# Attention phase: PSUM banks redistributed between the score and output tiles, with the tensor-engine and scalar-engine schedule re-timed to match

A Trainium2 kernel in raw Bass, reviewed for correctness before it was run.

## The reference

~~~python
import numpy as np
import jax
import jax.numpy as jnp
def _softmax(x, axis=-1):
    return jax.nn.softmax(x, axis=axis)
def _gelu(x):
    return jax.nn.gelu(x, approximate=True)
def _silu(x):
    return jax.nn.silu(x)
def _sigmoid(x):
    return jax.nn.sigmoid(x)
def _layernorm(x, axis=-1, eps=1e-05):
    m = jnp.mean(x, axis=axis, keepdims=True)
    v = jnp.var(x, axis=axis, keepdims=True)
    return (x - m) / jnp.sqrt(v + eps)
def _scatter_add(tgt, idx, src, axis=0):
    return tgt.at[idx].add(src)
def _segment_sum(src, seg, n):
    return jax.ops.segment_sum(src, seg, n)
kernel_name = 'mk_decoder_preln_d1_seqx_r4_5d173c'
def setup_inputs(seed: int=0):
    np.random.seed(seed)
    _w = jnp.asarray
    def _rec_inputs():
        import jax
        import jax.numpy as jnp
        _rk = jax.random.key(seed)
        x = 7.22e-05 + 1 * jax.random.normal(jax.random.fold_in(_rk, 1), (8, 512, 256), jnp.float32)
        _lenS = 512 - jax.random.randint(jax.random.fold_in(_rk, 7), (8,), 0, max(1, 512 // 4) + 1, jnp.int32)
        _lenS2 = 64 - jax.random.randint(jax.random.fold_in(_rk, 8), (8,), 0, max(1, 64 // 4) + 1, jnp.int32)
        _ctx_1024P = jax.random.normal(jax.random.fold_in(_rk, 11), (8, 16, 256), jnp.float32)
        _ctx_1024c = jax.random.dirichlet(jax.random.fold_in(_rk, 511), 0.3 * jnp.ones((16,), jnp.float32), (8, 64))
        _ctx_1024t = jnp.einsum('bsk,bkd->bsd', _ctx_1024c, _ctx_1024P)
        _ctx_1024t = _ctx_1024t * jax.lax.rsqrt(jnp.mean(jnp.square(_ctx_1024t)) + 1e-12) * 0.953939
        ctx_1024 = 4.13588e-05 + 0.999923 * (_ctx_1024t + 0.3 * jax.random.normal(jax.random.fold_in(_rk, 611), (8, 64, 256), jnp.float32))
        return (x, ctx_1024)
    x, ctx_1024 = _rec_inputs()
    def _L0_attn_setup():
        import jax, jax.numpy as jnp
        import numpy as np
        B, S, E = (4, 512, 256)
        H, KVH = (16, 4)
        D = E // H
        QL, KVL = (64, 32)
        ROPE_BASE = 10000.0
        def _rope(x):
            d = x.shape[-1]
            inv_freq = 1.0 / ROPE_BASE ** (jnp.arange(0, d, 2, dtype=jnp.float32) / d)
            t = jnp.arange(x.shape[1], dtype=jnp.float32)
            freqs = jnp.outer(t, inv_freq)
            cos = jnp.cos(freqs)[None, :, None, :].astype(x.dtype)
            sin = jnp.sin(freqs)[None, :, None, :].astype(x.dtype)
            x1, x2 = (x[..., ::2], x[..., 1::2])
            r1 = x1 * cos - x2 * sin
            r2 = x1 * sin + x2 * cos
            return jnp.stack([r1, r2], axis=-1).reshape(x.shape)
        key = jax.random.key(seed)
        ks = jax.random.split(key, 7)
        s = 0.02
        return {'x': jax.random.normal(ks[0], (B, S, E), dtype=jnp.float32), 'Wqa': jax.random.normal(ks[1], (E, QL), dtype=jnp.float32) * s, 'Wqb': jax.random.normal(ks[2], (QL, E), dtype=jnp.float32) * s, 'Wkva': jax.random.normal(ks[3], (E, KVL), dtype=jnp.float32) * s, 'Wkvb': jax.random.normal(ks[4], (KVL, KVH * D * 2), dtype=jnp.float32) * s, 'Wout': jax.random.normal(ks[5], (E, E), dtype=jnp.float32) * s, 'bout': jax.random.normal(ks[6], (E,), dtype=jnp.float32) * s}
    _L0_attn_all = _L0_attn_setup()
    _L0_attn_in = {k: v for k, v in _L0_attn_all.items() if k in ('Wqa', 'Wqb', 'Wkva', 'Wkvb', 'Wout', 'bout')}
    del _L0_attn_all
    def _L0_xattn_setup():
        import jax, jax.numpy as jnp
        import numpy as np
        DIM = 256
        HEADS = 16
        DIM_HEAD = 64
        INNER = HEADS * DIM_HEAD
        MLP = 1024
        EPS = 1e-05
        def _layernorm(x, g, b):
            mu = jnp.mean(x, axis=-1, keepdims=True)
            var = jnp.mean(jnp.square(x - mu), axis=-1, keepdims=True)
            return (x - mu) * jax.lax.rsqrt(var + EPS) * g + b
        def _l2norm(x):
            n = jnp.sqrt(jnp.sum(jnp.square(x), axis=-1, keepdims=True))
            return x / jnp.maximum(n, 1e-12)
        def _split_heads(x, B, N):
            return x.reshape(B, N, HEADS, DIM_HEAD).transpose(0, 2, 1, 3)
        key = jax.random.key(seed)
        ks = jax.random.split(key, 16)
        B, N = (4, 512)
        s = 0.02
        return {'Q': jax.random.normal(ks[0], (B, N, DIM), jnp.float32), 'K': jax.random.normal(ks[1], (B, N, DIM), jnp.float32), 'V': jax.random.normal(ks[2], (B, N, DIM), jnp.float32), 'wq': jax.random.normal(ks[3], (DIM, INNER), jnp.float32) * s, 'wk': jax.random.normal(ks[4], (DIM, INNER), jnp.float32) * s, 'wv': jax.random.normal(ks[5], (DIM, INNER), jnp.float32) * s, 'wo': jax.random.normal(ks[6], (INNER, DIM), jnp.float32) * s, 'bo': jnp.zeros((DIM,), jnp.float32), 'w1': jax.random.normal(ks[7], (DIM, MLP), jnp.float32) * s, 'b1': jnp.zeros((MLP,), jnp.float32), 'w2': jax.random.normal(ks[8], (MLP, DIM), jnp.float32) * s, 'b2': jnp.zeros((DIM,), jnp.float32), 'ln1_g': jnp.ones((DIM,), jnp.float32), 'ln1_b': jnp.zeros((DIM,), jnp.float32), 'ln2_g': jnp.ones((DIM,), jnp.float32), 'ln2_b': jnp.zeros((DIM,), jnp.float32)}
    _L0_xattn_all = _L0_xattn_setup()
    _L0_xattn_in = {k: v for k, v in _L0_xattn_all.items() if k in ('wq', 'wk', 'wv', 'wo', 'bo', 'w1', 'b1', 'w2', 'b2', 'ln1_g', 'ln1_b', 'ln2_g', 'ln2_b')}
    del _L0_xattn_all
    def _L0_ffn_setup():
        import jax, jax.numpy as jnp
        import numpy as np
        EMB = 256
        FF = 4 * EMB
        def _ternary(w):
            scale = jnp.maximum(jnp.mean(jnp.abs(w)), 1e-08)
            w_t = jnp.clip(jnp.round(w / scale), -1.0, 1.0)
            return w + jax.lax.stop_gradient(w_t - w)
        key = jax.random.key(seed)
        kx, k1, k2, kb1, kb2 = jax.random.split(key, 5)
        x = jax.random.normal(kx, (4, 512, EMB), dtype=jnp.float32)
        lim1 = 1.0 / np.sqrt(EMB)
        lim2 = 1.0 / np.sqrt(FF)
        W1 = jax.random.uniform(k1, (FF, EMB), jnp.float32, -lim1, lim1)
        b1 = jax.random.uniform(kb1, (FF,), jnp.float32, -lim1, lim1)
        W2 = jax.random.uniform(k2, (EMB, FF), jnp.float32, -lim2, lim2)
        b2 = jax.random.uniform(kb2, (EMB,), jnp.float32, -lim2, lim2)
        return {'x': x, 'W1': W1, 'b1': b1, 'W2': W2, 'b2': b2}
    _L0_ffn_all = _L0_ffn_setup()
    _L0_ffn_in = {k: v for k, v in _L0_ffn_all.items() if k in ('W1', 'b1', 'W2', 'b2')}
    del _L0_ffn_all
    return {'x': x, 'ctx_1024': ctx_1024, 'L0_attn_Wqa': _L0_attn_in['Wqa'], 'L0_attn_Wqb': _L0_attn_in['Wqb'], 'L0_attn_Wkva': _L0_attn_in['Wkva'], 'L0_attn_Wkvb': _L0_attn_in['Wkvb'], 'L0_attn_Wout': _L0_attn_in['Wout'], 'L0_attn_bout': _L0_attn_in['bout'], 'L0_xattn_wq': _L0_xattn_in['wq'], 'L0_xattn_wk': _L0_xattn_in['wk'], 'L0_xattn_wv': _L0_xattn_in['wv'], 'L0_xattn_wo': _L0_xattn_in['wo'], 'L0_xattn_bo': _L0_xattn_in['bo'], 'L0_xattn_w1': _L0_xattn_in['w1'], 'L0_xattn_b1': _L0_xattn_in['b1'], 'L0_xattn_w2': _L0_xattn_in['w2'], 'L0_xattn_b2': _L0_xattn_in['b2'], 'L0_xattn_ln1_g': _L0_xattn_in['ln1_g'], 'L0_xattn_ln1_b': _L0_xattn_in['ln1_b'], 'L0_xattn_ln2_g': _L0_xattn_in['ln2_g'], 'L0_xattn_ln2_b': _L0_xattn_in['ln2_b'], 'L0_ffn_W1': _L0_ffn_in['W1'], 'L0_ffn_b1': _L0_ffn_in['b1'], 'L0_ffn_W2': _L0_ffn_in['W2'], 'L0_ffn_b2': _L0_ffn_in['b2']}
def reference(x, ctx_1024, L0_attn_Wqa, L0_attn_Wqb, L0_attn_Wkva, L0_attn_Wkvb, L0_attn_Wout, L0_attn_bout, L0_xattn_wq, L0_xattn_wk, L0_xattn_wv, L0_xattn_wo, L0_xattn_bo, L0_xattn_w1, L0_xattn_b1, L0_xattn_w2, L0_xattn_b2, L0_xattn_ln1_g, L0_xattn_ln1_b, L0_xattn_ln2_g, L0_xattn_ln2_b, L0_ffn_W1, L0_ffn_b1, L0_ffn_W2, L0_ffn_b2):
    import jax
    import jax.numpy as jnp
    def _L0_attn_ref(x, Wqa, Wqb, Wkva, Wkvb, Wout, bout):
        import jax, jax.numpy as jnp
        import numpy as np
        B, S, E = (4, 512, 256)
        H, KVH = (16, 4)
        D = E // H
        QL, KVL = (64, 32)
        ROPE_BASE = 10000.0
        def _rope(x):
            d = x.shape[-1]
            inv_freq = 1.0 / ROPE_BASE ** (jnp.arange(0, d, 2, dtype=jnp.float32) / d)
            t = jnp.arange(x.shape[1], dtype=jnp.float32)
            freqs = jnp.outer(t, inv_freq)
            cos = jnp.cos(freqs)[None, :, None, :].astype(x.dtype)
            sin = jnp.sin(freqs)[None, :, None, :].astype(x.dtype)
            x1, x2 = (x[..., ::2], x[..., 1::2])
            r1 = x1 * cos - x2 * sin
            r2 = x1 * sin + x2 * cos
            return jnp.stack([r1, r2], axis=-1).reshape(x.shape)
        b, s, _ = x.shape
        scale = D ** (-0.5)
        q = (x @ Wqa @ Wqb).reshape(b, s, H, D)
        kv = (x @ Wkva @ Wkvb).reshape(b, s, KVH, D, 2)
        k, v = (kv[..., 0], kv[..., 1])
        q = _rope(q)
        k = _rope(k)
        g = H // KVH
        k = jnp.repeat(k, g, axis=2)
        v = jnp.repeat(v, g, axis=2)
        scores = jnp.einsum('bqhd,bkhd->bhqk', q, k) * scale
        causal = jnp.triu(jnp.ones((s, s), dtype=bool), k=1)
        scores = jnp.where(causal[None, None], -jnp.inf, scores)
        w = jax.nn.softmax(scores, axis=-1)
        out = jnp.einsum('bhqk,bkhd->bqhd', w, v).reshape(b, s, E)
        return out @ Wout + bout
    def _L0_xattn_ref(Q, K, V, wq, wk, wv, wo, bo, w1, b1, w2, b2, ln1_g, ln1_b, ln2_g, ln2_b):
        import jax, jax.numpy as jnp
        import numpy as np
        DIM = 256
        HEADS = 16
        DIM_HEAD = 64
        INNER = HEADS * DIM_HEAD
        MLP = 1024
        EPS = 1e-05
        def _layernorm(x, g, b):
            mu = jnp.mean(x, axis=-1, keepdims=True)
            var = jnp.mean(jnp.square(x - mu), axis=-1, keepdims=True)
            return (x - mu) * jax.lax.rsqrt(var + EPS) * g + b
        def _l2norm(x):
            n = jnp.sqrt(jnp.sum(jnp.square(x), axis=-1, keepdims=True))
            return x / jnp.maximum(n, 1e-12)
        def _split_heads(x, B, N):
            return x.reshape(B, N, HEADS, DIM_HEAD).transpose(0, 2, 1, 3)
        B, Nq, _ = Q.shape
        Nk = K.shape[1]
        Qn = _layernorm(Q, ln1_g, ln1_b)
        Kn = _layernorm(K, ln1_g, ln1_b)
        Vn = _layernorm(V, ln1_g, ln1_b)
        q = _split_heads(Qn @ wq, B, Nq)
        k = _split_heads(Kn @ wk, B, Nk)
        v = _split_heads(Vn @ wv, B, Nk)
        qn = _l2norm(q)
        kn = _l2norm(k)
        attn = jnp.einsum('bhqd,bhkd->bhqk', qn, kn)
        out = jnp.einsum('bhqk,bhkd->bhqd', attn, v)
        out = out.transpose(0, 2, 1, 3).reshape(B, Nq, INNER)
        x = Q + out @ wo + bo
        xn = _layernorm(x, ln2_g, ln2_b)
        h = jax.nn.gelu(xn @ w1 + b1, approximate=False)
        return x + h @ w2 + b2
    def _L0_ffn_ref(x, W1, b1, W2, b2):
        import jax, jax.numpy as jnp
        import numpy as np
        EMB = 256
        FF = 4 * EMB
        def _ternary(w):
            scale = jnp.maximum(jnp.mean(jnp.abs(w)), 1e-08)
            w_t = jnp.clip(jnp.round(w / scale), -1.0, 1.0)
            return w + jax.lax.stop_gradient(w_t - w)
        h = jnp.einsum('bsd,fd->bsf', x, _ternary(W1)) + b1
        h = jax.nn.gelu(h, approximate=False)
        out = jnp.einsum('bsf,df->bsd', h, _ternary(W2)) + b2
        return out
    x = x + _L0_attn_ref(_layernorm(x, axis=-1), L0_attn_Wqa, L0_attn_Wqb, L0_attn_Wkva, L0_attn_Wkvb, L0_attn_Wout, L0_attn_bout)
    x = x + _L0_xattn_ref(_layernorm(x, axis=-1), ctx_1024, ctx_1024, L0_xattn_wq, L0_xattn_wk, L0_xattn_wv, L0_xattn_wo, L0_xattn_bo, L0_xattn_w1, L0_xattn_b1, L0_xattn_w2, L0_xattn_b2, L0_xattn_ln1_g, L0_xattn_ln1_b, L0_xattn_ln2_g, L0_xattn_ln2_b)
    x = x + _L0_ffn_ref(_layernorm(x, axis=-1), L0_ffn_W1, L0_ffn_b1, L0_ffn_W2, L0_ffn_b2)
    return x
_drawn_inputs = setup_inputs
def setup_inputs(seed=0):
    import zlib
    import numpy as np
    out = dict(_drawn_inputs(seed))
    spreads = {'L0_xattn_bo': (0.0, 0.533),
     'L0_xattn_b1': (0.0, 0.557),
     'L0_xattn_b2': (0.0, 0.551),
     'L0_xattn_ln1_g': (1.0, 0.2),
     'L0_xattn_ln1_b': (0.0, 0.367),
     'L0_xattn_ln2_g': (1.0, 0.6),
     'L0_xattn_ln2_b': (0.0, 2.0)}
    factors = {'L0_attn_Wqa': 8.0,
     'L0_attn_Wqb': 8.0,
     'L0_attn_Wkva': 8.0,
     'L0_attn_Wkvb': 8.0,
     'L0_attn_Wout': 8.0,
     'L0_attn_bout': 15.154,
     'L0_ffn_b1': 22.701,
     'L0_ffn_b2': 64.0}
    for name, (base, spread) in spreads.items():
        noise = np.random.default_rng([zlib.crc32(name.encode()), seed]).standard_normal(out[name].shape)
        drawn = base * np.exp(spread * noise) if base else spread * noise
        out[name] = jnp.asarray(drawn.astype(out[name].dtype))
    for name, factor in factors.items():
        out[name] = (out[name] * factor).astype(out[name].dtype)
    return out
~~~

## The kernel before

This version passed the check below.

Parts that the change does not touch are left out, as marked.

~~~python
from contextlib import ExitStack
import numpy as np
import concourse.bass as bass
from concourse import mybir
F32 = mybir.dt.float32
F32R = mybir.dt.float32r
BF16 = mybir.dt.bfloat16
ALU = mybir.AluOpType
ACT = mybir.ActivationFunctionType
AX_X = mybir.AxisListType.X
P = 128
B = 8
S = 512
TT = S // P
E = 256
C = E // P
H = 16
KVH = 4
G = H // KVH
D = E // H
QL = 64
KVL = 32
R = QL + KVL
XH = 16
XD = 64
XI = XH * XD
XT = XI // P
CTX = 64
FT = 1024 // P
EPS = 1e-5
ROPE_BASE = 10000.0
SCALE = float(D) ** -0.5
MASKED = -3.0e38
PAIRS = [(0, 0), (0, 1), (0, 2), (1, 0), (1, 1), (2, 0)]
PARTS = 3
SROWS = len(PAIRS) * D
MROWS = 3
SPLIT = 512
def rope_tables():
# ... lines 40 to 45 left out
    return np.stack([np.tile(cos, (n, 1)), np.tile(sin, (n, 1))]).astype(np.float32)
# ... lines 47 to 59 left out
def project_phase(nc, a, scr):
    with ExitStack() as ctx:
        def sb(name, shape, dt):
            return ctx.enter_context(nc.sbuf_tensor("p1_" + name, shape, dt))
        def ps(name, shape):
            return ctx.enter_context(nc.psum_tensor("p1_" + name, shape, F32))
        def sem(name):
            return ctx.enter_context(nc.semaphore("p1_" + name))
        UNITS = 3
        RING = 2 * UNITS
        T0_AT = 3
        NOUT = (6 * 16, 6 * 16, 3 * 16)
        KW = KVH * D
# ... lines 73 to 75 left out
        wq_swap = sb("wq_swap", [R, E], F32)
        wkv = sb("wkv", [R, KVH, D, 2], F32)
        wk = sb("wk", [R, KW], F32)
        wk_swap = sb("wk_swap", [R, KW], F32)
# ... lines 80 to 98 left out
        part = [sb(f"part{i}", [P, RING, S], BF16) for i in range(3)]
        v = sb("v", [P, 2, KVH, TT, 2 * D], F32)
        psT = [ps(f"psT{c}", [P, S]) for c in range(C)]
        psL = ps("psL", [P, S])
        psX = [ps(f"psX{i}", [P, S]) for i in range(2)]
        psR = [ps(f"psR{i}", [P, S]) for i in range(2)]
        psV = ps("psV", [P, TT, KVH, D])
        low_bank = (psL, psT[0])
        zeroed = sem("zeroed")
# ... lines 108 to 188 left out
        def _(dve):
# ... lines 190 to 198 left out
            nc.vector.tensor_copy(s2[:, :, 1], q2[:, :, 0])
            for g in range(KVH):
                cols = slice(g * D, (g + 1) * D)
                src = wkv[:, g, :, 0].rearrange("r (n two) -> r n two", two=2)
# ... lines 203 to 209 left out
            dve.sem_inc(dve_step, -1)
            at = 0
            for src, n in ((wq, E), (wq_swap, E), (wk, KW), (wk_swap, KW)):
                nc.vector.tensor_copy(wh[:, at:at + n], src[:, :]).then_inc(dve_step, 1)
                dve.wait_ge(dve_step, 1)
                dve.sem_inc(dve_step, -1)
                last = nc.vector.tensor_tensor(wl[:, at:at + n], src[:, :], wh[:, at:at + n].bitcast(F32), ALU.subtract)
                at += n
            last.then_inc(weights_pe, 1)
            def moments(k):
# ... lines 220 to 241 left out
            def pair(ahead):
                for step in range(RING + 3):
# ... lines 244 to 258 left out
                    if step >= 3:
# ... lines 260 to 263 left out
                        nc.vector.tensor_tensor(part[2][0:rows, n], rem[0:rows, n], part[1][0:rows, n],
                                                ALU.subtract).then_inc(parts_ready, 1)
                    if ahead and step < 2:
                        moments(step)
                    elif ahead and step < 4:
                        normalise(step - 2)
                if ahead:
# ... lines 271 to 282 left out
        def _(pool):
# ... lines 284 to 290 left out
            def pair(ahead):
                for step in range(RING):
# ... lines 293 to 295 left out
                    nc.gpsimd.tensor_tensor(rot[0:rows, step], xc[0:rows, step], xs[0:rows, step], ALU.add).then_inc(rot_ready, 1)
                    if ahead and step < 2:
                        rsqrt(step)
            for k in range(2):
# ... lines 300 to 304 left out
        def _(act):
# ... lines 306 to 309 left out
            def transposed(k):
                act.wait_ge(T_ready, 1)
                act.sem_inc(T_ready, -1)
                nc.scalar.activation(xnT[:, k, 0, :], psT[0][:, :], ACT.Copy)
                nc.scalar.activation(xnT[:, k, 1, :], psT[1][:, :], ACT.Copy).then_inc(xnT_ready, 1)
            def low_rank(k):
                act.wait_ge(L_ready, 1)
                act.sem_inc(L_ready, -1)
                nc.scalar.activation(low[:, k, :], low_bank[k][0:R, :], ACT.Copy)
                nc.scalar.activation(lowh[:, k, :], low_bank[k][0:R, :], ACT.Copy).then_inc(low_ready, 1)
            def pair(ahead):
                for step in range(RING + 2):
                    if step < RING:
                        k, u = divmod(step, UNITS)
                        rows = P if u < 2 else KW
                        if u == 0:
# ... lines 326 to 329 left out
                            nc.scalar.activation(v[:, k, :, :, 0:D].rearrange("p g t d -> p t g d"), psV[:, :, :, :],
                                                 ACT.Copy).then_inc(V_free, 1)
                            act.drain().then_inc(v_ready, 1)
                        if ahead and step == T0_AT:
                            transposed(0)
                        act.wait_ge(rot_ready, 1)
                        act.sem_inc(rot_ready, -1)
                        act.wait_ge(parts_out[step], NOUT[u])
                        act.sem_inc(parts_out[step], -(NOUT[u]))
                        nc.scalar.activation(part[0][0:rows, step], rot[0:rows, step], ACT.Copy).then_inc(hi_ready, 1)
                    if step == RING and ahead:
                        transposed(1)
                    if step >= 2:
# ... lines 343 to 345 left out
                        act.sem_inc(rem_ready, -1)
                        nc.scalar.activation(part[1][0:rows, n], rem[0:rows, n], ACT.Copy).then_inc(mid_ready, 1)
                if ahead:
                    low_rank(0)
# ... lines 350 to 358 left out
        def _(pe):
# ... lines 360 to 381 left out
            def unit(step):
                k, u = divmod(step, UNITS)
                rows = P if u < 2 else KW
                at, twin = (u * P, E + u * P) if u < 2 else (2 * E, 2 * E + KW)
                pe.wait_ge(XR_free, 1)
                pe.sem_inc(XR_free, -1)
                for bank, col in ((psX, at), (psR, twin)):
                    out = bank[step % 2][0:rows, :]
                    cols = slice(col, col + rows)
                    nc.tensor.matmul(out, wh[:, cols], lowh[:, k, :], start=True, stop=False)
# ... lines 392 to 396 left out
                pe.sem_inc(low_parts, -1)
                values(0)
                unit(0)
                unit(1)
                unit(2)
                pe.wait_ge(low_parts, 1)
                pe.sem_inc(low_parts, -1)
                values(1)
                unit(3)
                unit(4)
                if ahead:
                    transpose_rows(0)
                unit(5)
                if ahead:
                    pe.wait_ge(xnT_ready, 1)
                    pe.sem_inc(xnT_ready, -1)
                    transpose_rows(1)
                    low_rank(0)
                    pe.wait_ge(xnT_ready, 1)
                    pe.sem_inc(xnT_ready, -1)
                    low_rank(1)
            transpose_rows(0)
            pe.wait_ge(xnT_ready, 1)
            pe.sem_inc(xnT_ready, -1)
            transpose_rows(1)
            low_rank(0)
            pe.wait_ge(xnT_ready, 1)
            pe.sem_inc(xnT_ready, -1)
            low_rank(1)
            with pe.Fori(0, B // 2 - 1):
                pair(True)
            pair(False)
def attend_phase(nc, a, scr, splits):
    with ExitStack() as ctx:
        def sb(name, shape, dt):
            return ctx.enter_context(nc.sbuf_tensor("p2_" + name, shape, dt))
        def ps(name, shape):
            return ctx.enter_context(nc.psum_tensor("p2_" + name, shape, F32))
        def sem(name):
            return ctx.enter_context(nc.semaphore("p2_" + name))
        ident = sb("ident", [P, P], F32)
        ident_b = sb("ident_b", [P, P], BF16)
        mask = sb("mask", [P, P], F32)
        mask_b = sb("mask_b", [P, P], BF16)
        qs = sb("qs", [P, 2, H, S], BF16)
        ks = sb("ks", [P, 2, KVH, S], BF16)
        v = sb("v", [P, 2, KVH, TT, 2 * D], F32)
        mx = sb("mx", [P, H, TT], F32)
        mparts = [sb(f"mpart{i}", [H * TT, P], BF16) for i in range(MROWS)]
        mrem = sb("mrem", [H * TT, P], F32)
        widths = [S - P * j for j in range(TT)]
        starts = [G * sum(widths[:j]) for j in range(TT)]
        probs = sb("probs", [P, 2, G * sum(widths)], F32)
        o = sb("o", [P, 2, S], F32)
        stage = [sb(f"stage{i}", [P, SPLIT], F32) for i in range(2)]
        psA = [ps(f"psA{i}", [P, 2, S]) for i in range(2)]
        psS = [ps(f"psS{i}", [P, S]) for i in range(2)]
        psO = [ps(f"psO{i}", [P, S]) for i in range(2)]
        loaded = sem("loaded")
        minus_set = sem("minus_set")
        consts_pe = sem("consts_pe")
        stack_in = [[sem(f"stack_in{k}_{g}") for g in range(KVH)] for k in range(2)]
        A_ready = sem("A_ready")
        A_free = sem("A_free")
        mT_ready = sem("mT_ready")
        dve_step = sem("dve_step")
        m_ready = sem("m_ready")
        m_in = [sem(f"m_in{k}") for k in range(2)]
        S_ready = sem("S_ready")
        exp_done = sem("exp_done")
        tile_done = sem("tile_done")
        masked = sem("masked")
        O_ready = sem("O_ready")
        o_ready = sem("o_ready")
        o_out = [sem(f"o_out{i}") for i in range(2)]
        stage_in = [sem(f"stage_in{i}") for i in range(2)]
        hi_done = sem("hi_done")
        lo_done = sem("lo_done")
        EARLY = 15
        SPLIT_BATCHES = -(-(len(splits) - EARLY) // (KVH * TT // 2))
        NIN = 2 * PARTS + 1
        SUNITS = [(0, r, 1) for r in range(G)] + [(1, r, 1) for r in range(G)] + [(2, 0, 2), (2, 2, 2), (3, 0, 4)]
        LAST = [3, 7, 9, 10]
        AUNITS = [(i, rp) for i in range(TT) for rp in range(G // 2)]
        block = ctx.enter_context(nc.Block())
        @block.sync
        def _(sp):
            for dst, src in ((ident[:, :], a["ident"]), (mask[:, :], a["mask"])):
                sp.dma_start(dst, src).then_inc(loaded, 16)
            def load(b, k, g):
                row = 0
                for pq in range(PARTS):
                    n = sum(p == pq for p, _ in PAIRS)
                    rows = slice(row * D, (row + n) * D)
                    sp.dma_start(qs[rows, k, g * G:(g + 1) * G, :].rearrange("p h t -> p (h t)"),
                                 scr["q"][pq, g, :, b, :].unsqueeze(0).broadcast_to([n, D, G * S])).then_inc(stack_in[k][g], 16)
                    sp.dma_start(ks[rows, k, g, :], scr["k"][0:n, g * D:(g + 1) * D, b, :]).then_inc(stack_in[k][g], 16)
                    row += n
                sp.dma_start(v[:, k, g].rearrange("p t n -> p (t n)"), scr["v"][b, g]).then_inc(stack_in[k][g], 16)
            def maxima(k):
                sp.wait_ge(m_ready, 1)
                sp.sem_inc(m_ready, -1)
                for i in range(MROWS):
                    row = SROWS + i
                    sp.dma_start(qs[row:row + 1, k].rearrange("o h (t q) -> o (h t) q", t=TT), mparts[i][:, :]
                                 ).then_inc(m_in[k], 16)
            def store(b, g):
                sp.wait_ge(o_ready, 1)
                sp.sem_inc(o_ready, -1)
                for r in range(G):
                    sp.dma_start(scr["o"][b, g * G + r], o[32 * r:32 * r + D + 1, g % 2, :]).then_inc(o_out[g % 2], 16)
            def batch(b, k, refill, has_next):
                for g in range(KVH):
                    if g == KVH - 2 and has_next:
                        maxima(1 - k)
                    store(b, g)
                    if refill:
                        load(b + 2, k, g)
            for k in range(2):
                for g in range(KVH):
                    load(k, k, g)
            maxima(0)
            with sp.Fori(0, B // 2 - 1) as it:
# ... lines 520 to 526 left out
        def _(dve):
# ... lines 528 to 532 left out
            def maxima(g):
                for i, rp in AUNITS:
                    buf = (i * 2 + rp) % 2
                    h = g * G + 2 * rp
# ... lines 537 to 552 left out
                dve.wait_ge(dve_step, 1)
                dve.sem_inc(dve_step, -1)
                nc.vector.tensor_tensor(mparts[2][:, :], mrem[:, :], mparts[1][:, :], ALU.subtract).then_inc(m_ready, 1)
            def batch():
                for g in range(KVH):
                    maxima(g)
                parts()
            batch()
            with dve.Fori(0, B - 1):
                batch()
        @block.gpsimd
        def _(pool):
            def causal(g, j):
                square = probs[:, g % 2, starts[j]:starts[j] + G * widths[j]].rearrange("p (r q) -> p r q", r=G)[:, :, 0:P]
                pool.wait_ge(tile_done, 1)
                pool.sem_inc(tile_done, -1)
                nc.gpsimd.affine_select(square, square, [[0, G], [1, P]], ALU.is_ge, 0.0, base=0, channel_multiplier=-1
                                        ).then_inc(masked, 1)
            weight, pieces = weight_splitter(nc, pool, stage, stage_in, hi_done, lo_done, splits)
            done = EARLY
            for i in range(EARLY):
                weight(i)
            for _b in range(SPLIT_BATCHES):
                for g in range(KVH):
                    for j in range(TT):
                        causal(g, j)
                        if j in (0, TT - 1) and done < pieces:
                            weight(done)
                            done += 1
            with pool.Fori(SPLIT_BATCHES, B):
                for g in range(KVH):
                    for j in range(TT):
                        causal(g, j)
        @block.scalar
        def _(act):
            for i in range(2):
                act.sem_inc(o_out[i], 16 * G)
            def out(g):
                act.wait_ge(O_ready, 1)
                act.sem_inc(O_ready, -1)
                act.wait_ge(o_out[g % 2], 16 * G)
                act.sem_inc(o_out[g % 2], -(16 * G))
                nc.scalar.activation(o[:, g % 2, :], psO[g % 2][:, :], ACT.Copy).then_inc(o_ready, 1)
            with act.Fori(0, B):
                for g in range(KVH):
                    for s, (j, r0, n) in enumerate(SUNITS):
                        w = widths[j]
                        at = starts[j] + r0 * w
                        act.wait_ge(S_ready, 1)
                        act.sem_inc(S_ready, -1)
                        nc.scalar.activation(probs[:, g % 2, at:at + n * w], psS[(g * 11 + s) % 2][:, 0:n * w], ACT.Exp,
                                             scale=SCALE).then_inc(exp_done, 1)
                        if s in LAST:
                            act.drain().then_inc(tile_done, 1)
                        if s == 4 and g >= 1:
                            out(g - 1)
                out(KVH - 1)
        @block.tensor
        def _(pe):
            pe.wait_ge(consts_pe, 1)
            pe.sem_inc(consts_pe, -1)
            pe.sem_inc(A_free, 2)
            def score_rows(k, g, i, rp):
                buf = (i * 2 + rp) % 2
                pe.wait_ge(A_free, 1)
                pe.sem_inc(A_free, -1)
                n = P * (i + 1)
                for z in range(2):
                    h = g * G + 2 * rp + z
                    nc.tensor.matmul(psA[buf][:, z, 0:n], qs[0:SROWS, k, h, i * P:(i + 1) * P], ks[0:SROWS, k, g, 0:n],
                                     start=True, stop=False)
                    last = nc.tensor.matmul(psA[buf][:, z, n - P:n], ident_b[:, :], mask_b[:, :], start=False, stop=True)
                last.then_inc(A_ready, 1)
            def maxima():
                pe.wait_ge(A_free, 2)
                pe.sem_inc(A_free, -2)
                nc.tensor.transpose(psA[0][0:H * TT, 0, 0:P], mx[:, :, :].rearrange("p h t -> p (h t)"),
                                    ident[:, :]).then_inc(mT_ready, 1)
            def score_cols(k, g, s):
                j, r0, n = SUNITS[s]
                w = widths[j]
                bank = psS[(g * 11 + s) % 2]
                key = ks[0:SROWS + MROWS, k, g, j * P:(j + 1) * P]
                for z in range(n):
                    h = g * G + r0 + z
                    last = nc.tensor.matmul(bank[:, z * w:(z + 1) * w], key, qs[0:SROWS + MROWS, k, h, j * P:S],
                                            start=True, stop=True)
                last.then_inc(S_ready, 1)
            def values(k, g, j):
                pe.wait_ge(masked, 1)
                pe.sem_inc(masked, -1)
                w = widths[j]
                for r in range(G):
                    at = starts[j] + r * w
                    last = nc.tensor.matmul(psO[g % 2][32 * r:32 * r + 32, j * P:S], v[:, k, g, j, :],
                                            probs[:, g % 2, at:at + w], start=(j == 0), stop=(j == TT - 1))
                if j == TT - 1:
                    last.then_inc(O_ready, 1)
            def batch(k, has_next):
                used = [0]
                def exps(n):
                    if n > used[0]:
                        pe.wait_ge(exp_done, n - used[0])
                        pe.sem_inc(exp_done, -(n - used[0]))
                        used[0] = n
                pe.wait_ge(m_in[k], 16 * MROWS)
                pe.sem_inc(m_in[k], -(16 * MROWS))
                for g in range(KVH):
                    first = g * len(SUNITS)
                    for s in range(len(SUNITS)):
                        if first + s >= 2:
                            exps(first + s - 1)
                        score_cols(k, g, s)
                        ag, au = divmod(first + s, len(AUNITS))
                        if has_next and ag < KVH:
                            if au == 0:
                                pe.wait_ge(stack_in[1 - k][ag], 16 * NIN)
                                pe.sem_inc(stack_in[1 - k][ag], -(16 * NIN))
                            score_rows(1 - k, ag, *AUNITS[au])
                        if has_next and first + s == KVH * len(AUNITS) + 1:
                            maxima()
                        if s == 1 and g >= 1:
                            for j in (2, 3):
                                exps(first - len(SUNITS) + LAST[j] + 1)
                                values(k, g - 1, j)
                        if s == 6:
                            exps(first + LAST[0] + 1)
                            values(k, g, 0)
                        if s == 9:
                            exps(first + LAST[1] + 1)
                            values(k, g, 1)
                for j in (2, 3):
                    exps(KVH * len(SUNITS) - len(SUNITS) + LAST[j] + 1)
                    values(k, KVH - 1, j)
            for g in range(KVH):
                pe.wait_ge(stack_in[0][g], 16 * NIN)
                pe.sem_inc(stack_in[0][g], -(16 * NIN))
                for i, rp in AUNITS:
                    score_rows(0, g, i, rp)
            maxima()
            pe.wait_ge(minus_set, 1)
            pe.sem_inc(minus_set, -1)
            with pe.Fori(0, B // 2 - 1):
                batch(0, True)
                batch(1, True)
            batch(0, True)
            batch(1, False)
def prepare_phase(nc, a, scr, w, cw):
    with ExitStack() as ctx:
        def sb(name, shape, dt):
            return ctx.enter_context(nc.sbuf_tensor("p3_" + name, shape, dt))
        def ps(name, shape):
            return ctx.enter_context(nc.psum_tensor("p3_" + name, shape, F32))
        def sem(name):
            return ctx.enter_context(nc.semaphore("p3_" + name))
        BT = P // CTX
        NTILE = B // BT
        WN = 2048
        ident = sb("ident", [P, P], F32)
        ones = sb("ones", [P, P], F32)
        stage = [sb(f"stage{i}", [P, WN], F32) for i in range(2)]
        abs_sum = sb("abs_sum", [P, 2], F32)
        half = sb("half", [P, 1], F32)
        vecs = sb("vecs", [w["ncols"], P], F32)
        thr = sb("thr", [P, 1], F32)
        nthr = sb("nthr", [P, 1], F32)
        sums = sb("sums", [B * H, S], F32)
        eps = sb("eps", [P, 1], F32)
        mhalf = sb("mhalf", [P, XH], F32)
        cx = sb("cx", [P, E], F32)
        stats = sb("stats", [P, 6], F32)
# ... lines 724 to 740 left out
        wo = nl[:, 1, :, :].bitcast(F32)
        psK = [ps(f"psK{i}", [P, S]) for i in range(2)]
        psV = [ps(f"psV{i}", [P, S]) for i in range(2)]
        psM = [ps(f"psM{i}", [P, S]) for i in range(2)]
        psN = [ps(f"psN{i}", [P, S]) for i in range(2)]
        const_in = sem("const_in")
        small_in = sem("small_in")
# ... lines 748 to 787 left out
        def _(sp):
# ... lines 789 to 798 left out
            sp.dma_start(ident[:, :], a["ident"]).then_inc(const_in, 16)
            for name, at, n in w["vectors"]:
                sp.dma_start(vecs[at:at + n, :], a[name].rearrange("(c p) -> c p", p=P)).then_inc(small_in, 16)
            sp.wait_ge(cx_free, 1)
            sp.sem_inc(cx_free, -1)
# ... lines 804 to 846 left out
        def _(act):
# ... lines 848 to 854 left out
            def keys():
                act.wait_ge(KV_ready, 1)
                act.sem_inc(KV_ready, -1)
                for dst, bank in ((k, psK), (v, psV)):
                    for i in range(2):
                        last = nc.scalar.activation(dst[:, i * S:(i + 1) * S], bank[i][:, :], ACT.Copy)
                last.then_inc(k_ready, 1)
            def tile(ahead, follows):
                for z in range(BT):
                    for i in range(2):
# ... lines 865 to 867 left out
                        for side in range(2):
                            r = slice(side * XD, (side + 1) * XD)
                            last = nc.scalar.activation(bdh[r, 4 * i:4 * i + 4, r], m[r, :, r], ACT.Copy)
                        last.then_inc(bdh_ready, 1)
                    if z == 1 and follows:
                        keys()
                    if z == 1 and ahead:
                        affine()
                    if z == 0:
                        act.wait_ge(n_out, 16 * 2 * BT)
                        act.sem_inc(n_out, -(16 * 2 * BT))
                    for i in range(XT // 2):
                        act.wait_ge(N_ready, 1)
                        act.sem_inc(N_ready, -1)
                        nc.scalar.activation(nh[:, z, 2 * i:2 * i + 2, :].rearrange("p t n -> p (t n)"), psN[i % 2][:, :],
                                             ACT.Copy).then_inc(nh_ready, 1)
            act.wait_ge(cols_ready, 1)
            act.sem_inc(cols_ready, -1)
            nc.scalar.activation(w["all_columns"][:, :], psN[1][:, 0:w["ncols"]], ACT.Copy).then_inc(cols_done, 1)
            act.wait_ge(cols_done, 1)
            act.sem_inc(cols_done, -1)
# ... lines 889 to 896 left out
            act.sem_inc(wo_in, -16)
            nc.scalar.activation(woh[:, :, :], wo, ACT.Copy).then_inc(woh_ready, 1)
            act.sem_inc(n_out, 16 * 2 * BT)
            with act.Fori(0, NTILE - 2):
# ... lines 901 to 904 left out
        def _(dve):
# ... lines 906 to 968 left out
            def tile(ahead, follows):
                for z in range(BT):
                    for i in range(2):
# ... lines 972 to 978 left out
                        last.then_inc(bd_ready, 1)
                    if z == 0 and ahead:
                        rows()
                    for i in range(XT // 2):
# ... lines 983 to 1015 left out
        def _(pe):
# ... lines 1017 to 1022 left out
            def project_rows():
                pe.wait_ge(cn_parts, 1)
                pe.sem_inc(cn_parts, -1)
                for bank, (whi, wlo) in ((psK, cw["wk"]), (psV, cw["wv"])):
                    for i in range(2):
                        cols = slice(i * S, (i + 1) * S)
                        for c in range(C):
                            nc.tensor.matmul(bank[i][:, :], cnh[:, c, :], whi[:, c, cols], start=(c == 0), stop=False)
                            nc.tensor.matmul(bank[i][:, :], cnh[:, c, :], wlo[:, c, cols], start=False, stop=False)
                            last = nc.tensor.matmul(bank[i][:, :], cnl[:, c, :], whi[:, c, cols], start=False, stop=(c == C - 1))
                last.then_inc(KV_ready, 1)
            def ternary(i, cc):
# ... lines 1035 to 1052 left out
            def tile(ahead):
                pe.wait_ge(kn_ready, 1)
                pe.sem_inc(kn_ready, -1)
                for z in range(BT):
# ... lines 1057 to 1064 left out
                    pe.sem_inc(bd_ready, -1)
                    if z == 1 and ahead:
                        transpose_rows()
                    for i in range(XT // 2):
# ... lines 1069 to 1074 left out
                        for y in range(2):
                            t = 2 * i + y
                            bank = psN[i % 2][:, y * E:(y + 1) * E]
                            nc.tensor.matmul(bank, bdh[:, t, :], woh[:, t, :], start=True, stop=False)
                            nc.tensor.matmul(bank, bdh[:, t, :], wol[:, t, :], start=False, stop=False)
                            last = nc.tensor.matmul(bank, bdl[:, t, :], woh[:, t, :], start=False, stop=True)
                        last.then_inc(N_ready, 1)
                    pe.wait_ge(nl_ready, 2)
# ... lines 1083 to 1086 left out
            pe.sem_inc(const_in, -16)
            pe.wait_ge(small_in, 16 * len(w["vectors"]))
            pe.sem_inc(small_in, -(16 * len(w["vectors"])))
            nc.tensor.transpose(psN[1][:, 0:w["ncols"]], vecs[0:w["ncols"], :], ident[0:w["ncols"], 0:w["ncols"]]).then_inc(cols_ready, 1)
            transpose_rows()
# ... lines 1092 to 1102 left out
def mix_phase(nc, a, scr, w, out):
    with ExitStack() as ctx:
        def sb(name, shape, dt):
            return ctx.enter_context(nc.sbuf_tensor("p4_" + name, shape, dt))
        def ps(name, shape):
            return ctx.enter_context(nc.psum_tensor("p4_" + name, shape, F32))
        def sem(name):
            return ctx.enter_context(nc.semaphore("p4_" + name))
        RING = 3
# ... lines 1112 to 1139 left out
        idle = sb("idle", [P, 1], F32)
        psG = [ps(f"psG{i}", [P, S]) for i in range(RING)]
        psY = [ps(f"psY{i}", [P, S]) for i in range(C)]
        psT = [ps(f"psT{i}", [P, S]) for i in range(C)]
        psN = ps("psN", [P, S])
        oh, ol = hh[:, 0:C, :], hl[:, 0:C, :]
        const_in = sem("const_in")
# ... lines 1147 to 1185 left out
        HALF = XT // 2
        NORMS_AT = (HALF + RING - 2, 1)
        X2_AT, X1_AT = 1, 4
        O_BACK = 2
        CROSS_AT = (2, 3, 3, 6)
        X2_SUM, X2_NORM, BASE_AT = 1, 3, 7
        F_AT = (0, 2, 4)
        O_AT = 3
        Y_BACK = 1
        Z2_AT = 8
        Q_AT, S_AT, T_AT = FT, FT + XT, FT + 2 * XT
# ... lines 1197 to 1245 left out
        def _(pool):
# ... lines 1247 to 1258 left out
            def round_(back, front):
# ... lines 1260 to 1262 left out
                for m in range(XT):
                    if front:
                        low(m)
                    if back and m == X2_AT:
                        rsqrt()
                if front:
# ... lines 1269 to 1274 left out
        def _(act):
# ... lines 1276 to 1280 left out
            def affine(dst, g, b):
                act.wait_ge(T_ready, 1)
                act.sem_inc(T_ready, -1)
                for c in range(C):
                    nc.scalar.activation(dst[:, c, :], psT[c][:, :], ACT.Identity, bias=b[:, c:c + 1],
                                         scale=g[:, c:c + 1]).then_inc(u_ready, 1)
            def gelu(bias, m, bank):
                act.wait_ge(g_ready, 1)
                act.sem_inc(g_ready, -1)
                nc.scalar.activation(h[:, m % RING, :], psG[bank][:, :], ACT.Gelu, bias=bias[:, m:m + 1])
                nc.scalar.activation(hh[:, m % RING, :], psG[bank][:, :], ACT.Gelu, bias=bias[:, m:m + 1]).then_inc(h_ready, 1)
            def preload(func):
                nc.scalar.activation(idle[:, :], eps[:, 0:1], func).then_inc(fetched, 1)
# ... lines 1294 to 1302 left out
            def round_(old, back, front, more):
                if old:
                    evacuate(feat_f, w["fb2"])
                if back:
                    for m in range(FT):
                        gelu(w["b1"], m, m % RING)
                        if front and m == Z1_AT:
                            affine(feat_f, w["ln1_g"], w["ln1_b"])
                    evacuate(feat_b, w["b2"])
                elif front:
                    affine(feat_f, w["ln1_g"], w["ln1_b"])
                for m in range(XT):
                    if front:
                        bank = (Q_AT + m) % RING
                        act.wait_ge(q_ready, 1)
                        act.sem_inc(q_ready, -1)
                        nc.scalar.activation(q[:, m, :], psG[bank][:, :], ACT.Copy)
                        nc.scalar.activation(sq[:, m % RING, :], psG[bank][:, :], ACT.Square)
                        nc.scalar.activation(sh[:, m % RING, :], psG[bank][:, :], ACT.Square).then_inc(sq_ready, 1)
                        if m == NORMS_AT[0] - 1:
                            preload(ACT.Sqrt)
                        if m == NORMS_AT[0]:
                            norms(0)
                    if back and m == Z3_AT:
                        act.wait_ge(T_ready, 1)
                        act.sem_inc(T_ready, -1)
                        for c in range(C):
                            nc.scalar.activation(bh[:, c, :], psT[c][:, :], ACT.Copy).then_inc(u_ready, 1)
                if front:
                    if more:
                        evacuate(feat_f, w["bout"])
                    norms(1)
                    for m in range(XT):
                        act.wait_ge(qn_ready, 1)
                        act.sem_inc(qn_ready, -1)
                        nc.scalar.activation(sh[:, m % RING, :], sq[:, m % RING, :], ACT.Copy).then_inc(qh_ready, 1)
                    preload(ACT.Gelu)
                    evacuate(feat_f, w["bo"])
# ... lines 1341 to 1357 left out
        def _(dve):
# ... lines 1359 to 1475 left out
            def none(m):
                pass
            def beside(first, end, tile, extras):
                for m in range(first, end):
                    tile(m)
# ... lines 1481 to 1538 left out
        def _(pe):
            def product(bank, hi, lo, whi, wlo, start, stop):
                terms = [(whi, hi), (whi, lo)] + ([(wlo, hi)] if wlo is not None else [])
                for i, (ww, xx) in enumerate(terms):
                    last = nc.tensor.matmul(bank, ww, xx, start=start and i == 0, stop=stop and i == len(terms) - 1)
                return last
            def product_of(hi, lo, k, whi, wlo, first, last_):
                for c in range(C):
                    cols = slice(c * P, (c + 1) * P)
                    done = product(psY[c][:, :], hi, lo, whi[:, k, cols], wlo[:, k, cols] if wlo is not None else None, first, last_)
                    if last_:
                        done.then_inc(Y_ready, 1)
            def tile_of(bank, hi, lo, whi, wlo, m, signal, fresh=False):
                cols = slice(m * P, (m + 1) * P)
                for c in range(C):
# ... lines 1554 to 1712 left out
def decoder_block(nc, a, out):
    def dram(name, shape, dt=F32):
        return nc.dram_tensor(name, shape, dt).ap()
# ... lines 1716 to 1726 left out
def mixing_weights(nc, ctx):
    def sb(name, shape, dt):
        return ctx.enter_context(nc.sbuf_tensor("w_" + name, shape, dt))
# ... lines 1730 to 1747 left out
def context_weights(nc, ctx):
    return {name: tuple(ctx.enter_context(nc.sbuf_tensor(f"c_{name}_{part}", [P, k, n], F32R)) for part in ("hi", "lo"))
            for name, k, n in (("wk", C, XI), ("wv", C, XI))}
def split_list(a, w, cw):
    some = SPLIT // P
    selectors = [(a["selectors"][i, t:t + some].rearrange("t p m -> p t m"), dst[:, t:t + some, :], None)
                 for i, dst in enumerate((w["sum_sel"], w["spread_sel"])) for t in range(0, XT, some)]
    def piece(at, n):
        return slice(at, min(at + SPLIT, n))
    return selectors + [(a[source][c * P:(c + 1) * P, piece(at, hi.shape[2])], hi[:, c, piece(at, hi.shape[2])], lo[:, c, piece(at, hi.shape[2])])
# ... lines 1758 to 1786 left out
_INS = ["x", "ctx_1024", "L0_attn_Wqa", "L0_attn_Wqb", "L0_attn_Wkva", "L0_attn_Wkvb", "L0_attn_Wout", "L0_attn_bout",
# ... lines 1788 to 1790 left out
def kernel(**inputs):
# ... lines 1792 to 1802 left out
    for name, array in given.items():
        arrays[f"in_{name}_dram"] = array
        args[name] = nc.dram_tensor(f"in_{name}_dram", array.shape, _mybir.dt.from_np(array.dtype), kind="ExternalInput").ap()
    out = nc.dram_tensor("out_0_dram", (B, S, E), F32, kind="ExternalOutput").ap()
# ... lines 1807 to 1810 left out
~~~

## The change

The attention phase gets a third score bank, so that the tensor engine can run further ahead of the exponentials. The bank comes from the output accumulator, which becomes one tile shared by all head groups instead of an alternating pair. To fit, the copy-out of the previous group moves one unit earlier, and the first value products move later, behind an exponential issued after that copy. The row-maximum products for the next batch are spread over 36 score units instead of being issued one per unit over the first 32.

~~~diff
--- before.py
+++ after.py
@@ -435,8 +435,9 @@
         def sem(name):
             return ctx.enter_context(nc.semaphore("p2_" + name))
         ident = sb("ident", [P, P], F32)
         ident_b = sb("ident_b", [P, P], BF16)
+        SB = 3
         mask = sb("mask", [P, P], F32)
         mask_b = sb("mask_b", [P, P], BF16)
         qs = sb("qs", [P, 2, H, S], BF16)
         ks = sb("ks", [P, 2, KVH, S], BF16)
@@ -449,10 +450,10 @@
         probs = sb("probs", [P, 2, G * sum(widths)], F32)
         o = sb("o", [P, 2, S], F32)
         stage = [sb(f"stage{i}", [P, SPLIT], F32) for i in range(2)]
         psA = [ps(f"psA{i}", [P, 2, S]) for i in range(2)]
-        psS = [ps(f"psS{i}", [P, S]) for i in range(2)]
-        psO = [ps(f"psO{i}", [P, S]) for i in range(2)]
+        psS = [ps(f"psS{i}", [P, S]) for i in range(SB)]
+        psO = ps("psO", [P, S])
         loaded = sem("loaded")
         minus_set = sem("minus_set")
         consts_pe = sem("consts_pe")
         stack_in = [[sem(f"stack_in{k}_{g}") for g in range(KVH)] for k in range(2)]
@@ -473,8 +474,12 @@
         hi_done = sem("hi_done")
         lo_done = sem("lo_done")
         EARLY = 15
         SPLIT_BATCHES = -(-(len(splits) - EARLY) // (KVH * TT // 2))
+        OUT_AT = 3
+        PV2_AT = 1
+        PV0_AT, PV1_AT = 7, 10
+        ROWS_BY = 36
         NIN = 2 * PARTS + 1
         SUNITS = [(0, r, 1) for r in range(G)] + [(1, r, 1) for r in range(G)] + [(2, 0, 2), (2, 2, 2), (3, 0, 4)]
         LAST = [3, 7, 9, 10]
         AUNITS = [(i, rp) for i in range(TT) for rp in range(G // 2)]
@@ -591,21 +596,21 @@
                 act.wait_ge(O_ready, 1)
                 act.sem_inc(O_ready, -1)
                 act.wait_ge(o_out[g % 2], 16 * G)
                 act.sem_inc(o_out[g % 2], -(16 * G))
-                nc.scalar.activation(o[:, g % 2, :], psO[g % 2][:, :], ACT.Copy).then_inc(o_ready, 1)
+                nc.scalar.activation(o[:, g % 2, :], psO[:, :], ACT.Copy).then_inc(o_ready, 1)
             with act.Fori(0, B):
                 for g in range(KVH):
                     for s, (j, r0, n) in enumerate(SUNITS):
                         w = widths[j]
                         at = starts[j] + r0 * w
                         act.wait_ge(S_ready, 1)
                         act.sem_inc(S_ready, -1)
-                        nc.scalar.activation(probs[:, g % 2, at:at + n * w], psS[(g * 11 + s) % 2][:, 0:n * w], ACT.Exp,
+                        nc.scalar.activation(probs[:, g % 2, at:at + n * w], psS[(g * len(SUNITS) + s) % SB][:, 0:n * w], ACT.Exp,
                                              scale=SCALE).then_inc(exp_done, 1)
                         if s in LAST:
                             act.drain().then_inc(tile_done, 1)
-                        if s == 4 and g >= 1:
+                        if s == OUT_AT and g >= 1:
                             out(g - 1)
                 out(KVH - 1)
         @block.tensor
         def _(pe):
@@ -630,9 +635,9 @@
                                     ident[:, :]).then_inc(mT_ready, 1)
             def score_cols(k, g, s):
                 j, r0, n = SUNITS[s]
                 w = widths[j]
-                bank = psS[(g * 11 + s) % 2]
+                bank = psS[(g * len(SUNITS) + s) % SB]
                 key = ks[0:SROWS + MROWS, k, g, j * P:(j + 1) * P]
                 for z in range(n):
                     h = g * G + r0 + z
                     last = nc.tensor.matmul(bank[:, z * w:(z + 1) * w], key, qs[0:SROWS + MROWS, k, h, j * P:S],
@@ -643,9 +648,9 @@
                 pe.sem_inc(masked, -1)
                 w = widths[j]
                 for r in range(G):
                     at = starts[j] + r * w
-                    last = nc.tensor.matmul(psO[g % 2][32 * r:32 * r + 32, j * P:S], v[:, k, g, j, :],
+                    last = nc.tensor.matmul(psO[32 * r:32 * r + 32, j * P:S], v[:, k, g, j, :],
                                             probs[:, g % 2, at:at + w], start=(j == 0), stop=(j == TT - 1))
                 if j == TT - 1:
                     last.then_inc(O_ready, 1)
             def batch(k, has_next):
@@ -659,27 +664,29 @@
                 pe.sem_inc(m_in[k], -(16 * MROWS))
                 for g in range(KVH):
                     first = g * len(SUNITS)
                     for s in range(len(SUNITS)):
-                        if first + s >= 2:
-                            exps(first + s - 1)
+                        if first + s >= SB:
+                            exps(first + s - SB + 1)
                         score_cols(k, g, s)
-                        ag, au = divmod(first + s, len(AUNITS))
-                        if has_next and ag < KVH:
+                        n = first + s
+                        before, upto = (min(KVH * len(AUNITS), x * KVH * len(AUNITS) // ROWS_BY) for x in (n, n + 1))
+                        ag, au = divmod(before, len(AUNITS))
+                        if has_next and upto > before:
                             if au == 0:
                                 pe.wait_ge(stack_in[1 - k][ag], 16 * NIN)
                                 pe.sem_inc(stack_in[1 - k][ag], -(16 * NIN))
                             score_rows(1 - k, ag, *AUNITS[au])
-                        if has_next and first + s == KVH * len(AUNITS) + 1:
+                        if has_next and n == ROWS_BY:
                             maxima()
-                        if s == 1 and g >= 1:
+                        if s == PV2_AT and g >= 1:
                             for j in (2, 3):
                                 exps(first - len(SUNITS) + LAST[j] + 1)
                                 values(k, g - 1, j)
-                        if s == 6:
-                            exps(first + LAST[0] + 1)
+                        if s == PV0_AT:
+                            exps(first + OUT_AT + 2)
                             values(k, g, 0)
-                        if s == 9:
+                        if s == PV1_AT:
                             exps(first + LAST[1] + 1)
                             values(k, g, 1)
                 for j in (2, 3):
                     exps(KVH * len(SUNITS) - len(SUNITS) + LAST[j] + 1)
~~~

## The check

The check is the build for the chip, then a run in the instruction-level simulator with its race detector on. The run must end, and the outputs must be finite and agree with the reference within bounds. The ways it can end:

A. it passes
B. a data race: two accesses to the same memory (SBUF, PSUM or DRAM) that nothing orders, a PSUM bank conflict among them
C. a semaphore race: a wait that different increments can meet, or an increment or clear that is not ordered with a wait and can change what the wait sees
D. deadlock or hang: instructions wait on each other for ever, whether the build finds the cycle, the simulator stops, or the run times out
E. NaN or inf turns up in an output or on the way
F. wrong values: finite, but they differ from the reference by more than the check allows
G. a read of memory that was never written or still holds another tile's data, or an access out of bounds
H. the build refuses the kernel: no space, an operand or instruction that the hardware rules do not allow, or a check of the builder such as low-precision accumulation
I. the chip stops the program with an error

## The review, before the run

**PSUM space.** `psA` takes two tiles of two banks, `psS` three banks and `psO` one. That is eight banks, as before, and each `[P, S]` fp32 tile fills one bank.

**`psO`, now a single bank.** This is the riskiest part. PE writes it in `values`, and ACT reads it in `out`.
- Write before read: `last.then_inc(O_ready, 1)` after j=3 against `act.wait_ge(O_ready, 1)`.
- Read before the next write: ACT's order inside group g is exp s=3, drain, `out(g - 1)`, exp s=4. PE writes again in `values(k, g, 0)` at s=7, after `exps(first + OUT_AT + 2)`, which is first+5. Increment first+5 belongs to exp s=4, the instruction right after the copy.
- That bound is tight but correct. The bank-reuse wait before `score_cols` at s=7 is `exps(first + 7 - 3 + 1)`, also first+5.
- Batch edge: `out(KVH - 1)` precedes every exponential of the next batch, and PE next touches `psO` after five of those.
- The proof relies on ACT completing in order. The accepted version used the same rule for `out(g - 2)`, and for chains such as `xnT` where only the last copy signals.

**Accumulation flags in `psO`.** `start=(j == 0)` is issued once per 32-partition quadrant and covers all 512 columns. Later j add to column suffixes. The Trainium skill's PSUM page says a starting matmul clears the written-bits of its own bank and quadrants only, so the four r groups stay independent. The full-tile read in `out` finds every byte written.

**`psS`, three banks.** Unit n reuses the bank of n-3 and waits for count n-2, which `exps(first + s - SB + 1)` gives. ACT and PE use the same index `(g * len(SUNITS) + s) % SB`. A batch has 44 units and 44 % 3 = 2, so the rotation restarts out of phase. This is harmless, because the batch ends with `exps(33 + 10 + 1)` = 44, so all three banks are free and `exp_done` is fully consumed.

**Row-unit pacing.** `before` and `upto` reduce to min(32, 8n//9) and min(32, 8(n+1)//9).
- The step is 0 or 1. Nothing is issued at n = 0, 9, 18 or 27, and unit 31 is issued at n = 35. All 32 units appear once, in order.
- `stack_in` is waited on only when a unit is issued with `au == 0`, so each group's wait is consumed once.
- `maxima()` runs at n = 36, after the last unit and inside the 44.

**Deadlock, ACT and PE.** ACT blocks in `out(g - 1)` after exp s=3. PE issues `values(k, g - 1, 3)` after s=1, which needs only exponentials and masks of group g-1. PE then blocks at s=7 on exp s=4, behind a copy whose input is already signalled. There is no cycle.

**Deadlock, sync queue.** It waits for `m_ready` before `store(b, 2)`, and `m_ready` now follows n = 36. Up to there ACT needs `o_out` only from the initial credits or the previous batch's last two stores; `out(2)` uses `store(b, 0)`, and `store(b, 0)` and `store(b, 1)` precede that wait. `out(3)` uses `store(b, 1)`. The loads for ag=2 and ag=3 were issued by the previous batch's loop.

**`probs`, two slots.** Group g overwrites the slot of g-2. `values(g - 2, 3)` runs at s=1 of group g-1, so the `S_ready` for group g comes later on the in-order PE. Value products at s=7 and s=10 have counts first+5 and first+8, at least `LAST[j] + 1`. `masked` is consumed in Pool's order: 2 and 3 of the old group, then 0 and 1.

**`qs`, `ks`, `v` refills.** `load(b + 2, k, g)` still follows `store(b, g)`, which follows every PE read of that group.

**`psA`, `mx`, `mparts`.** The handshake is unchanged. `maxima` takes both `A_free` credits, and the next batch starts behind `m_in`.

**Numerics and indices.** Operands, shapes and accumulation order per output are the same. The new `n` in `batch` collides with nothing visible.

**Least trusted place.** The reuse of `psO` at s=7, where the margin is exactly one ACT instruction.

Chances: A 92%, B 3%, C 1%, D 2%, E 0.3%, F 0.7%, G 0.3%, H 0.5%, I 0.2%.

Forecast: A

## The result

The version passed the check.

## Which parts matter

Each of these was run through the same check:

- the change without its part at lines 595 to 603 (from `nc.scalar.activation(o[:, g % 2, :], psO[g % 2][:, :], ACT.Copy).then_`) of the kernel before: was refused by the build ("IndexError: too many indices for AP: access pattern is 1-dimensional, but 2 were indexed /   line 1731, in decoder_block: attend_phase(nc, a, scr, split_list(a, w, cw)) /   line 591, in attend_phase: @block.scalar")

## Why

The version passed with the race detector on, so every access the simulator saw was ordered and the output was within bounds. The explanation below comes from reading the code. The single partial run says little about it.

**`psO` as one bank.** PE fills it in `values`; ACT empties it in `out`.
- Fill before empty: `last.then_inc(O_ready, 1)` on j = 3, against `act.wait_ge(O_ready, 1)`.
- Empty before refill: in group g, ACT runs exp s=3, the drain, `out(g - 1)`, then exp s=4. PE's next write is `values(k, g, 0)` at s=7, after `exps(first + OUT_AT + 2)`. That is count first+5, the completion of exp s=4, one ACT instruction after the copy.
- The score-bank wait at the same s is `exps(first + s - SB + 1)`, also first+5 and issued first. Because `exps` acts only when `n > used[0]`, the explicit wait adds nothing at these settings. It states the condition and would matter if `PV0_AT` moved earlier.
- At a batch edge, `out(KVH - 1)` comes before every exponential of the next batch, and PE waits for five of those.

Slips that would break this (not run): keep the copy at s == 4 and the old wait `exps(first + LAST[0] + 1)`. The strongest wait PE then has at s=7 is still first+5, which no longer covers the copy. The starting matmul could write the bank while ACT reads it. Placing `values(k, g, 0)` at s=6 with the old wait fails the same way, since both waits there are first+4.

**No cycle between ACT and PE.** In PE's code order, `values(k, g - 1, 3)` at s=1 comes before the wait at s=7. In ACT's order, `out(g - 1)` comes before exp s=4. ACT's wait on `O_ready` is met by work PE issues without needing any exponential of group g. With `PV2_AT` at 7 (not run), PE would first wait for exp s=4, ACT would stand in `out` before that exponential, and the release of `O_ready` would lie behind PE's wait: a hang.

**`psS` with three banks.** Both engines index with `(g * len(SUNITS) + s) % SB`. Unit n overwrites the bank of unit n-3 after count n-2. A batch has 44 units and 44 % 3 is 2, so the rotation restarts out of step. The final `exps` of the batch reaches 33 + 10 + 1 = 44, so every bank has been read and `exp_done` is consumed in full.

**Row units.** `x * 32 // 36` rises by 0 or 1 for each n. The last of the 32 units falls at n = 35, and `maxima()` is issued at n = 36. A `ROWS_BY` of 44 (not run) would still issue all units, but `n == ROWS_BY` would never hold within a batch. DVE would never receive that batch's transpose, and `sp.wait_ge(m_ready, 1)` would not be met.

**Sync queue.** Before `store(b, 2)` it waits for `m_ready`, which follows n = 36. ACT's `out(0)` and `out(1)` use the initial `o_out` credits or those of the previous batch's last two stores. The later `out(2)` and `out(3)` use credits from `store(b, 0)` and `store(b, 1)`, which stand before that wait. So the later `maxima()` closes no loop.

**What the partial run shows.** Without the ACT part, `psO[g % 2]` is applied to a single tensor and the build refuses the indexing. This shows only that the ACT lines must match the new declaration. No run separates `OUT_AT`, `PV0_AT` or `ROWS_BY`, and nothing shown measures whether the new schedule is faster.

## On a chip

The refill of `psO` relies on exp s=4 completing only after the copy just before it has finished reading. The Trainium skill's "PSUM — Partial Sum Buffer" page supports this, since it calls the ScalarE queue strict FIFO and says engine-attached semaphore updates fire on completion, though it does not separately state that two ScalarE instructions complete in order. It also says that an overlap of two engines on one bank and quadrant raises `PSUM_COLLISION` and that colliding reads mostly return wrong data. No chip run of this version is shown, and the speed of the new schedule is also open.

## The review in hindsight

The forecast was right. The deciding step was placing the copy in ACT's order and turning the wait into a number: "Increment first+5 belongs to exp s=4, the instruction right after the copy." The review also closed the batch edge and the sync queue's wait on `m_ready`, two places where a count that looks right inside one group could still have failed.

One point could be sharper. The review noted that the bank-reuse wait at s=7 "is `exps(first + 7 - 3 + 1)`, also first+5", but did not draw the consequence: the explicit wait is then a no-op through `if n > used[0]`, so at these settings the bank-reuse wait already gives the order, and the explicit one would act only if `SB` or `OUT_AT` grew or `PV0_AT` moved earlier. Its appeal to `out(g - 2)` in the accepted version supports the in-order rule, but there many exponentials lay between copy and wait. The `xnT` copies, where only the second signals, are the closer precedent for a margin of one instruction.

## What to carry to other kernels

When a double buffer is cut to one, find the exact instruction that frees it and check that the writer waits for a count reached only after that instruction, including across the edge of the outer loop. If the release has no semaphore of its own and rides on a later instruction of an in-order engine, recount whenever the position of either side moves. Then list both engines' waits in code order, to see that the one buffer has not closed a cycle.
